# A change to a kernel

A Trainium2 kernel in raw Bass. Each change is traced through the code before it is run; then its result is given, and at the end why.

## The inputs

From the reference program:

~~~python
kernel_name = 'mk_hybrid_d2_jaxref_r8_b90b2f'
~~~

The reference program's inputs, by name, type and shape:

~~~text
L0_attn_a_x: float32 [8, 256, 128]
L0_attn_a_w_aq: float32 [128, 8, 128]
L0_attn_a_w_ak: float32 [128, 8, 128]
L0_attn_a_w_av: float32 [128, 8, 128]
L0_attn_a_w_ao: float32 [8, 128, 128]
L0_attn_b_Wq: float32 [128, 128]
L0_attn_b_bq: float32 [128]
L0_attn_b_Wk: float32 [128, 128]
L0_attn_b_bk: float32 [128]
L0_attn_b_Wv: float32 [128, 128]
L0_attn_b_bv: float32 [128]
L0_attn_b_Wp: float32 [128, 128]
L0_attn_b_bp: float32 [128]
L0_attn_b_Wo: float32 [128, 128]
L0_attn_b_bo: float32 [128]
L0_attn_b_u: float32 [1, 16, 1, 8]
L0_attn_b_v: float32 [1, 16, 1, 8]
L0_ffn_Wr: float32 [128, 8]
L0_ffn_br: float32 [8]
L0_ffn_W_up: float32 [4, 128, 341]
L0_ffn_b_up: float32 [4, 341]
L0_ffn_W_down: float32 [8, 341, 128]
L0_ffn_b_down: float32 [8, 128]
L1_attn_a_Wq: float32 [128, 128]
L1_attn_a_Wk: float32 [128, 128]
L1_attn_a_Wv: float32 [128, 128]
L1_attn_a_Wo: float32 [128, 128]
L1_attn_a_bo: float32 [128]
L1_attn_b_qkv_w: float32 [384, 128]
L1_attn_b_temperature: float32 [16, 1, 1]
L1_attn_b_proj_w: float32 [128, 128]
L1_attn_b_proj_b: float32 [128]
L1_ffn_gate_w: float32 [16, 128]
L1_ffn_expert_bias: float32 [16]
L1_ffn_w1: float32 [16, 128, 128]
L1_ffn_w2: float32 [16, 128, 128]
L1_ffn_w3: float32 [16, 128, 128]
L1_ffn_sw1: float32 [128, 128]
L1_ffn_sw2: float32 [128, 128]
L1_ffn_sw3: float32 [128, 128]
~~~

## The kernel

This version passes the check below. Parts that the changes do not touch are left out, as marked.

~~~python
from contextlib import ExitStack
import numpy as np
import concourse.bass as bass
from concourse import mybir
P = 128
BATCH, SEQ, DM = 8, 256, 128
TILES = BATCH * SEQ // P
PER = SEQ // P
EPS = 1e-5
BIG = 1e30
ALU = mybir.AluOpType
ACT = mybir.ActivationFunctionType
# ... lines 13 to 26 left out
def linker(engine, sem, start, passed=None):
# ... lines 28 to 35 left out
def wait_if(engine, sem, value):
    if not isinstance(value, int) or value > 0:
        engine.wait_ge(sem, value)
# ... lines 39 to 45 left out
    for it in range(PER):
        nc.vector.bn_stats(B["stats"][:, it, :], tile_of(X, PER * b + it)).then_inc(S["stats"], 1)
    wait_apart(dve, S["stats"], PER * b + PER, S["dve_passed"])
    for it in range(PER):
        nc.vector.bn_aggr(B["mv"][:, it, :], B["stats"][:, it, :]).then_inc(S["var"], 1)
def dve_standardise(nc, dve, S, B, X, b, reusable):
    dve.wait_ge(S["var"], PER * b + PER)
    dve.wait_ge(S["rstd"], b + 1)
    reusable()
    for it in range(PER):
        nc.vector.tensor_scalar(B["xn"][:, it, :], tile_of(X, PER * b + it), B["mv"][:, it, 0:1], B["rstd"][:, it:it + 1],
                                ALU.subtract, ALU.mult).then_inc(S["xn"], 1)
def pool_rstd(nc, pool, S, B, b):
    wait_apart(pool, S["var"], PER * b + PER, S["pool_passed"])
    nc.gpsimd.tensor_scalar(B["veps"][:], B["mv"][:, :, 1], EPS, None, ALU.add).then_inc(S["vareps"], 1)
    pool.wait_ge(S["vareps"], b + 1)
    nc.gpsimd.tensor_tensor(B["rstd"][:], B["veps"][:], B["mhalf"][:], ALU.pow).then_inc(S["rstd"], 1)
LN_SEMS = "dve_passed pool_passed stats var vareps rstd xn xn_T xT "
CHUNK = 512
CHUNKS = BATCH * SEQ // CHUNK
CT = CHUNK // P
def all_layernorm_buffers(sb):
    return dict(stats=sb("stats", [P, TILES, 6]), mv=sb("mv", [P, TILES, 2]), veps=sb("veps", [P, TILES]),
                mhalf=sb("mhalf", [P, TILES]), rstd=sb("rstd", [P, TILES]), xn=sb("xn", [P, TILES, DM]))
def nothing(c):
    pass
def dve_layernorm_all(nc, dve, S, B, X, after=nothing):
    def statistics(c):
        tiles = range(c * CT, (c + 1) * CT)
        for n in tiles:
            nc.vector.bn_stats(B["stats"][:, n, :], X[:, n, :]).then_inc(S["stats"], 1)
        for n in tiles:
            dve.wait_ge(S["stats"], n + 1)
            nc.vector.bn_aggr(B["mv"][:, n, :], B["stats"][:, n, :]).then_inc(S["var"], 1)
    def standardise(c):
        dve.wait_ge(S["rstd"], c + 1)
        for n in range(c * CT, (c + 1) * CT):
            xn = nc.vector.tensor_scalar(B["xn"][:, n, :], X[:, n, :], B["mv"][:, n, 0:1], B["rstd"][:, n:n + 1],
                                         ALU.subtract, ALU.mult)
        xn.then_inc(S["xn"], 1)
    statistics(0)
    for c in range(1, CHUNKS):
        statistics(c)
        standardise(c - 1)
        after(c - 1)
    standardise(CHUNKS - 1)
    after(CHUNKS - 1)
def pool_rstd_all(nc, pool, S, B):
    for c in range(CHUNKS):
        a = slice(c * CT, (c + 1) * CT)
        pool.wait_ge(S["var"], (c + 1) * CT)
        nc.gpsimd.tensor_scalar(B["veps"][:, a], B["mv"][:, a, 1], EPS, None, ALU.add).then_inc(S["vareps"], 1)
        pool.wait_ge(S["vareps"], c + 1)
        nc.gpsimd.tensor_tensor(B["rstd"][:, a], B["veps"][:, a], B["mhalf"][:, a], ALU.pow).then_inc(S["rstd"], 1)
def pe_router(nc, pe, S, B, ident, turned, zT, router_w, logits, loads, after=nothing):
    def route(c):
        if c == 0:
            pe.wait_ge(S["loaded"], 16 * loads)
        pe.wait_ge(S["zT"], c + 1)
        for n in range(c * CT, (c + 1) * CT):
            mm = nc.tensor.matmul(logits[:, n, :], zT[:, n * P:(n + 1) * P], router_w[:], start=True, stop=True)
        mm.then_inc(S["router"], 1)
        after(c)
    for c in range(CHUNKS):
        pe.wait_ge(S["xn"], c + 1)
        if c >= len(turned):
            pe.wait_ge(S["zT"], c + 1 - len(turned))
        for t in range(CT):
            mm = nc.tensor.transpose(turned[c % len(turned)][:, t, :], B["xn"][:, c * CT + t, :], ident[:])
        mm.then_inc(S["xn_T"], 1)
        if c:
            route(c - 1)
    route(CHUNKS - 1)
def act_router(nc, act, S, turned, zT, after=nothing):
    for c in range(CHUNKS):
        act.wait_ge(S["xn_T"], c + 1)
        nc.scalar.copy(zT[:, c * CHUNK:(c + 1) * CHUNK], turned[c % len(turned)][:].rearrange("p t c -> p (t c)")
                       ).then_inc(S["zT"], 1)
        after(c)
ALL_LN_SEMS = "stats var vareps rstd xn xn_T zT router "
WH, WD = 8, 128
DEPTH = 4
SCALE = 1.0 / WD
KEYS = [P * (it + 1) for it in range(PER)]
# ... lines 130 to 137 stand in the diff
    loaded = {name: ctx.enter_context(nc.semaphore(name)) for name in dict.fromkeys(signals.values())}
    return W, [(W[name][:], args[name], loaded[signals[name]]) for name in shapes], loaded
def wide_attention(nc, stage, X, ident, weights, loaded, x_rest_loaded, sp_beside, pool_beside, pool_last):
    with ExitStack() as ctx:
        def sb(name, shape, dt=F32):
            return ctx.enter_context(nc.sbuf_tensor(f"{stage}_{name}", shape, dt))
        def ps(name, shape, dt=F32):
            return ctx.enter_context(nc.psum_tensor(f"{stage}_{name}", shape, dt))
# ... lines 146 to 152 stand in the diff
        qk = sb("qk", [P, DEPTH, 2, SEQ])
        sneg = sb("sneg", [P, DEPTH, ALLK])
        nmax = sb("nmax", [P, DEPTH, PER])
        prob = sb("prob", [P, DEPTH, ALLK])
        total = sb("total", [P, DEPTH, PER])
# ... lines 158 to 176 stand in the diff
        def act_xT(act, b, par):
            wait_if(act, S["xn_T"], b + 1)
            wait_if(act, S["qk_mm"], WH * (b - 1))
            wait_if(act, S["v_mm"], 4 * (b - 1))
            nc.scalar.copy(xT[par][:], ps_x[:, 0:SEQ]).then_inc(S["xT"], 1)
        def pe_v(pe, b, par, i):
            wait_if(pe, S["xT"], b + 1)
# ... lines 184 to 191 stand in the diff
            wait_if(act, S["o"], WH * (b - 1))
            nc.scalar.copy(v[par][:, i // 2, (i % 2) * 512:(i % 2 + 1) * 512], ps_v[:]).then_inc(S["v"], 1)
        def first(b, h=0):
            return isinstance(b, int) and b == 0 and h == 0
        def pe_project(pe, b, par, h):
            n = WH * b + h
            if first(b, h):
                pe.wait_ge(loaded["qk_loaded"], 32)
            wait_if(pe, S["xT"], b + 1)
            wait_if(pe, S["by_cos"], n - 1)
            nc.tensor.matmul(ps_qk[h % 2][:, 0, :], wq[:, h, :], xT[par][:], start=True, stop=True)
            nc.tensor.matmul(ps_qk[h % 2][:, 1, :], wk[:, h, :], xT[par][:], start=True, stop=True).then_inc(S["qk_mm"], 1)
        def act_swap(act, b, par, h):
            n, d, half = WH * b + h, h % DEPTH, WD // 2
            wait_if(act, S["qk_mm"], n + 1)
            wait_if(act, S["by_sin"], n + 1 - DEPTH)
            nc.scalar.copy(swapped[0:half, d, :, :], ps_qk[h % 2][half:WD, :, :])
            nc.scalar.copy(swapped[half:WD, d, :, :], ps_qk[h % 2][0:half, :, :]).then_inc(S["swapped"], 1)
        def dve_rotate(dve, b, par, h):
            n, d = WH * b + h, h % DEPTH
            if first(b, h):
                dve.wait_ge(loaded["tables_loaded"], 32)
            wait_if(dve, S["swapped"], n + 1)
            wait_if(dve, S["qk"], n + 1 - DEPTH)
            def table(i):
                return rot[:, i:i + 1, :].to_broadcast([P, 2, SEQ])
            nc.vector.tensor_tensor(by_cos[:, d, :, :], ps_qk[h % 2][:], table(0), ALU.mult).then_inc(S["by_cos"], 1)
            nc.vector.tensor_tensor(by_sin[:, d, :, :], swapped[:, d, :, :], table(1), ALU.mult).then_inc(S["by_sin"], 1)
        def pool_rotate(pool, b, par, h):
            n, d = WH * b + h, h % DEPTH
            wait_if(pool, S["by_cos"], n + 1)
            wait_if(pool, S["by_sin"], n + 1)
            wait_if(pool, S["scores"], n + 1 - DEPTH)
            nc.gpsimd.tensor_tensor(qk[:, d, :, :], by_cos[:, d, :, :], by_sin[:, d, :, :], ALU.add).then_inc(S["qk"], 1)
        def pe_scores(pe, b, par, h):
            n, d = WH * b + h, h % DEPTH
            wait_if(pe, S["qk"], n + 1)
            wait_if(pe, S["sneg1"], n - 1)
            for it in range(PER):
                mm = nc.tensor.matmul(ps_s[h % 2][:, OFF[it]:OFF[it] + KEYS[it]], qk[:, d, 0, it * P:(it + 1) * P],
                                      qk[:, d, 1, 0:KEYS[it]], start=True, stop=True)
            mm.then_inc(S["scores"], 1)
        def dve_max(dve, b, par, h):
            n, d = WH * b + h, h % DEPTH
            wait_if(dve, S["scores"], n + 1)
            read = PER * (n + 1 - DEPTH)
            if not isinstance(read, int) or read > 0:
                wait_apart(dve, S["exp"], read, S["dve_passed"])
            for it in range(PER):
                a = slice(OFF[it], OFF[it] + KEYS[it])
                nc.vector.tensor_tensor_reduce(sneg[:, d, a], ps_s[h % 2][:, a], mask[:, a], -SCALE, BIG, ALU.add, ALU.min,
                                               nmax[:, d, it:it + 1]).then_inc(S[f"sneg{it}"], 1)
        def act_exp(act, b, par, h):
            n, d = WH * b + h, h % DEPTH
            wait_if(act, S["probn"], n + 1 - DEPTH)
            for it in range(PER):
                a = slice(OFF[it], OFF[it] + KEYS[it])
                wait_if(act, S[f"sneg{it}"], n + 1)
                nc.scalar.activation(prob[:, d, a], sneg[:, d, a], ACT.Exp, bias=nmax[:, d, it:it + 1], scale=-1.0,
                                     accum_out=total[:, d, it:it + 1]).then_inc(S["exp"], 1)
        def dve_normalise(dve, b, par, h):
            n, d = WH * b + h, h % DEPTH
            wait_if(dve, S["exp"], PER * n + PER)
            nc.vector.reciprocal(inv[:, d, :], total[:, d, :]).then_inc(S["inv"], 1)
            wait_if(dve, S["inv"], n + 1)
            wait_if(dve, S["p_tr"], n + 1 - DEPTH)
            for it in range(PER):
                a = slice(OFF[it], OFF[it] + KEYS[it])
                last = nc.vector.tensor_scalar(probn[:, d, a], prob[:, d, a], inv[:, d, it:it + 1], None, ALU.mult)
            last.then_inc(S["probn"], 1)
        BLOCKS = [(0, 0, 0), (1, 0, P), (1, 1, 2 * P)]
        def pe_transpose_p(pe, b, par, h):
            n, d = WH * b + h, h % DEPTH
            wait_if(pe, S["probn"], n + 1)
            wait_if(pe, S["pT"], n)
            for it, jt, col in BLOCKS:
                mm = nc.tensor.transpose(ps_p[:, col:col + P], probn[:, d, OFF[it] + jt * P:OFF[it] + (jt + 1) * P], ident[:])
            mm.then_inc(S["p_tr"], 1)
        def act_pT(act, b, par, h):
            n, d = WH * b + h, h % DEPTH
            wait_if(act, S["p_tr"], n + 1)
            wait_if(act, S["o"], n + 1 - DEPTH)
            nc.scalar.copy(pT[:, d, :], ps_p[:, 0:ALLK]).then_inc(S["pT"], 1)
# ... lines 275 to 314 stand in the diff
                    pe_values(pe, *head)
                for head in later(b, par, n, TURN):
                    pe_transpose_p(pe, *head)
                for head in later(b, par, n, MAX):
                    pe_scores(pe, *head)
                if has(b + 1) and n == 2:
                    pe_transpose_x(pe, b + 1)
# ... lines 322 to 335 stand in the diff
                    act_swap(act, *head)
                for head in later(b, par, n, MAX):
                    act_exp(act, *head)
                if has(b + 1) and n == 2:
                    act_xT(act, b + 1, 1 - par)
                if has(b + 1) and n >= 6:
                    for i in (0, 1):
                        act_v(act, b + 1, 1 - par, 2 * (n - 6) + i)
        def dve_turn(dve, b, par):
            for n in range(WH):
                for head in later(b, par, n, NORM):
                    dve_normalise(dve, *head)
                for head in later(b, par, n, MAX):
                    dve_max(dve, *head)
                for head in later(b, par, n, ROT):
                    dve_rotate(dve, *head)
                if has(b + 1) and n == 0:
                    if first(b):
                        dve.wait_ge(x_rest_loaded, 16)
                    dve_statistics(nc, dve, S, B, X, b + 1)
                if has(b + 1) and n == 1:
                    dve_standardise(nc, dve, S, B, X, b + 1, lambda: wait_if(dve, S["xn_T"], b + 1))
                if has(b - 1) and n == LAST:
                    dve_residual(dve, b - 1)
        def pool_turn(pool, b, par):
            for n in range(WH):
                for head in later(b, par, n, ROT):
                    pool_rotate(pool, *head)
                if has(b + 1) and n == 0:
                    pool_rstd(nc, pool, S, B, b + 1)
                if isinstance(b, int) and b == 1:
                    pool_beside(pool, n)
        def program(eng, turn):
            for b in range(-1, 2):
                turn(eng, b, b % 2)
            with eng.Fori(1, BATCH // 2 - 1) as pair:
                turn(eng, 2 * pair, 0)
                turn(eng, 2 * pair + 1, 1)
            for b in range(BATCH - 2, BATCH + 1):
                turn(eng, b, b % 2)
# ... lines 376 to 387 stand in the diff
                nc.gpsimd.memset(B["mhalf"][:], -0.5).then_inc(S["mhalf"], 1)
                pool.wait_ge(S["mhalf"], 1)
                program(pool, pool_turn)
                pool_last(pool)
            @block.sync
            def _(sp):
                sp_beside(sp)
        clear_semaphores(nc, S)
HEADS, HD = 16, 8
SLOT = 64
PAIRS = HEADS // 2
QUAD = 4
QUADS = HEADS // QUAD
GROUPS = HEADS // 2 * PER
KROWS = 6 * HD
COLS = 32
def group(n):
    quad, t, s = n // 4, n // 2 % 2, n % 2
    return quad, t, s, (QUAD * quad + s, QUAD * quad + s + 2)
def pair_of(t, quad, s):
    first = QUAD * quad + s
    return t[:, first:first + 3:2]
def narrow_constants(nc, ctx):
    shapes = {"q3": ([P, PER, HEADS, SLOT], BF16, 0.0), "k3": ([P, PER, HEADS, SLOT], BF16, 0.0),
              "qv3": ([P, PER, HEADS, SLOT], BF16, 0.0), "m3": ([P, PER, 2, SLOT], BF16, 0.0),
              "v1": ([P, PER, HEADS, COLS], F32, 1.0), "mhalf": ([P, PER], F32, -0.5),
              "half": ([P, 2 * PER], F32, 0.5), "ones": ([1, P], F32, 1.0)}
    made = {name: ctx.enter_context(nc.sbuf_tensor(name, shape, dt)) for name, (shape, dt, _) in shapes.items()}
    return made, [(made[name], value) for name, (_, _, value) in shapes.items()]
def narrow_weights(nc, ctx, stage, args):
    def sb(name, width, rows=P):
        return ctx.enter_context(nc.sbuf_tensor(f"{stage}_{name}", [rows, width], F32))
    W = {"wqkv": sb("wqkv", 3 * DM), "wo": sb("wo", DM), "bo": sb("bo", DM, 1)}
    loads = [(W["wqkv"][:, i * DM:(i + 1) * DM], args["w"][i]) for i in range(3)] + [
        (W["wo"][:], args["wo"]), (W["bo"][:], args["bo"].rearrange("(a n) -> a n", a=1))]
    if "b" in args:
        W |= {"bqkv": sb("bqkv", 3 * DM)}
        loads += [(W["bqkv"][:, i * DM:(i + 1) * DM], row_on_all(args["b"][i])) for i in range(3)]
    for name in ("u", "v", "bp", "temperature"):
        if name in args:
            W |= {name: sb(name, HEADS if name == "temperature" else DM)}
            loads.append((W[name][:], row_on_all(args[name])))
    if "wp" in args:
        W |= {"wp": sb("wp", DM), "embT": sb("embT", SEQ)}
        loads += [(W["wp"][:], args["wp"]), (W["embT"][:], args["embT"])]
    return W, loads
def narrow_attention(nc, stage, kind, X, ident, ident_bf, constants, weights, args):
    rel, causal, l2 = kind == "rel", kind == "causal", kind == "l2"
    exp_scale = 1.0 if l2 else float(1.0 / np.sqrt(np.float32(HD)))
    with ExitStack() as ctx:
        def sb(name, shape, dt=F32):
            return ctx.enter_context(nc.sbuf_tensor(f"{stage}_{name}", shape, dt))
        def ps(name, shape, dt=F32):
            return ctx.enter_context(nc.psum_tensor(f"{stage}_{name}", shape, dt))
        B = layernorm_buffers(sb) | {"mhalf": constants["mhalf"]}
        wqkv, wo, bo = (weights[name] for name in ("wqkv", "wo", "bo"))
        q3, k3, v1, ones = (constants[name] for name in ("q3", "k3", "v1", "ones"))
        qkv = sb("qkv", [P, TILES, 3 * DM])
        xT = sb("xT", [P, SEQ])
        qT = [sb(f"qT{i}", [P, PAIRS, SEQ], BF16) for i in range(2)]
        kT = [sb(f"kT{i}", [P, PAIRS, SEQ], BF16) for i in range(2)]
        qr = sb("qr", [P, PER, DM])
        kr = sb("kr", [P, PER, DM])
        nmax = sb("nmax", [P, PER, HEADS])
        pT = sb("pT", [P, PER, HEADS, SEQ])
        oU = sb("oU", [P, 2, 2, SEQ])
        rinv = sb("rinv", [P, PER, HEADS // 2])
        o = sb("o", [P, PER, DM])
        oT = sb("oT", [P, SEQ])
        ps_x = ps("ps_x", [P, 512])
        ps_o = ps("ps_o", [P, 2, SEQ])
        ps_t = [ps(f"ps_t{i}", [P, 512]) for i in range(2)]
        ps_n = [ps(f"ps_n{i}", [P, 2, SEQ]) for i in range(2)]
        ps_w = [ps(f"ps_w{i}", [P, 2, SEQ]) for i in range(2)]
        ps_m = ps_n[0][:].rearrange("p a i -> p (a i)").bitcast(BF16)[:, 0:SEQ]
        ps_tb = [t[:].bitcast(BF16).rearrange("p (c i) -> p c i", i=SEQ) for t in ps_t]
        S = semaphores(nc, stage, LN_SEMS + """sp_passed act_passed qkv_mm qkv
            q3 k3 q_hi k_hi v1 q_tr k_tr qT_a qT_b kT_a kT_b scores nmax pv oU turned rinv o o_tr oT r x dve_stack pool_stack""")
        if not rel:
            nrest = sb("nrest", [P, PER, HEADS])
# ... lines 468 to 482 left out
        if rel:
# ... lines 484 to 495 left out
            scr = nc.dram_tensor(f"{stage}_scr", [BATCH, HEADS, SEQ * (SEQ + 1)], F32)
            S |= semaphores(nc, stage, """pos_mm posn pos3 pos_tr prepare qv qu qv_hi qv3 qv_tr qvT_a qvT_b dve_stack_v pscores
                psb written0 written1 written2 written3 shifted0 shifted1 shifted2 shifted3 prob p_tr pT""")
# ... lines 499 to 502 left out
        def slots(t3, it, first, n, step=1):
            v = t3[:, it, :, :].rearrange("p h (s e) -> p h s e", e=HD)
            return v[:, :, first:first + (n - 1) * step + 1:step, :]
# ... lines 506 to 512 left out
        if rel:
            with nc.Block() as block:
                @block.tensor
                def _(pe):
                    for it in range(PER):
                        nc.tensor.matmul(ps_x[:, it * DM:(it + 1) * DM], embT[:, it * P:(it + 1) * P], wp[:], start=True,
# ... lines 519 to 528 left out
                def _(dve):
                    for it in range(PER):
                        dve.wait_ge(S["pos_mm"], PER)
                        nc.vector.tensor_tensor(posn[:, it, :], ps_x[:, it * DM:(it + 1) * DM], bp[:], ALU.add).then_inc(S["posn"], 1)
# ... lines 533 to 557 left out
                def _(act):
                    act.wait_ge(S["pos_tr"], 1)
                    nc.scalar.copy(posT[:, 0:PAIRS // 2, :], ps_tb[0])
        def pe_transpose_x(pe, b):
# ... lines 562 to 567 left out
            for it in range(PER):
                mm = nc.tensor.transpose(ps_x[:, it * P:(it + 1) * P], B["xn"][:, it, :], ident[:])
            mm.then_inc(S["xn_T"], 1)
        def pe_project(pe, b, groups_done=0):
            wait_if(pe, S["xT"], b + 1)
            if rel:
                wait_if(pe, S["qvT_a"], b)
                wait_if(pe, S["qvT_b"], b)
                wait_if(pe, S["pT"], groups_done)
# ... lines 577 to 579 left out
            for it in range(PER):
                nc.tensor.matmul(ps_t[it][:, 0:3 * DM], xT[:, it * P:(it + 1) * P], wqkv[:], start=True, stop=True
                                 ).then_inc(S["qkv_mm"], 1)
        def act_xT(act, b):
            wait_if(act, S["xn_T"], b + 1)
            wait_if(act, S["qkv_mm"], PER * b)
            nc.scalar.copy(xT[:], ps_x[:, 0:SEQ]).then_inc(S["xT"], 1)
        def act_qkv(act, b):
            for it in range(PER):
                wait_if(act, S["qkv_mm"], PER * b + it + 1)
                nc.scalar.copy(tile_of(qkv, PER * b + it), ps_t[it][:, 0:3 * DM]).then_inc(S["qkv"], 1)
# ... lines 591 to 636 left out
        def act_stack(act, b, *tiles):
            for it in tiles or range(PER):
                sources_ready(act, b, it, True)
                wait_apart(act, S["q_tr"], 2 * b, S["act_passed"])
                nc.scalar.copy(slots(q3, it, 0, 3), rep(q_source(b, it), 3)).then_inc(S["q_hi"], 1)
                wait_apart(act, S["k_tr"], 2 * b, S["act_passed"])
                nc.scalar.copy(slots(k3, it, 0, 2, 3), rep(k_source(b, it), 2))
                nc.scalar.copy(slots(k3, it, 5, 1), rep(k_source(b, it), 1)).then_inc(S["k_hi"], 1)
# ... lines 645 to 676 left out
        def copy_half(eng, h, dst):
            f = nc.scalar.copy if h == 0 else nc.vector.tensor_copy
            return f(dst[:, h * PAIRS // 2:(h + 1) * PAIRS // 2, :], ps_tb[h])
        def pe_transpose_q(pe, b, projected, groups_done=0):
            wait_if(pe, S["q3"], PER * b + PER)
            for h, e in enumerate("ab"):
                wait_if(pe, S["qkv"], PER * projected)
                if rel:
                    wait_if(pe, S["pT"], groups_done)
                pe_transpose(q3, h, S["q_tr"])
        def pe_transpose_k(pe, b, groups_done=0):
            wait_if(pe, S["k3"], PER * b + PER)
            for h, e in enumerate("ab"):
                wait_if(pe, S["qT_" + e], b + 1)
                if rel:
                    wait_if(pe, S["pT"], groups_done)
# ... lines 693 to 740 left out
        def act_mT(act, b):
            wait_if(act, S["m_tr"], b + 1)
            wait_if(act, S["scoresT"], GROUPS * b)
            nc.scalar.copy(mT[:], ps_m).then_inc(S["mT"], 1)
        def pe_scoresT(pe, b, par, n):
            quad, jt, s, hs = group(n)
# ... lines 747 to 750 left out
            q0 = P * jt if causal else 0
            rows = slice(SLOT * s, SLOT * s + KROWS)
            for r, h in enumerate(hs):
                nc.tensor.matmul(ps_w[s][:, r, q0:SEQ], kT[par][rows, h // 2, jt * P:(jt + 1) * P], qT[par][rows, h // 2, q0:SEQ],
# ... lines 755 to 759 left out
        def act_exp(act, b, n):
            quad, jt, s, hs = group(n)
            q0 = P * jt if causal else 0
            wait_if(act, S["scoresT"], GROUPS * b + n + 1)
            wait_if(act, S["pv"], QUADS * (b - 1) + quad + 1)
            nc.scalar.activation(pair_of(pT[:, jt, :, q0:SEQ], quad, s), ps_w[s][:, :, q0:SEQ], ACT.Exp,
                                 scale=exp_scale).then_inc(S["expd"], 1)
        def act_v1(act, b):
            wait_if(act, S["qkv"], PER * b + PER)
            wait_apart(act, S["pv"], QUADS * b, S["act_passed"])
            for it in range(PER):
                copied = nc.scalar.copy(v1[:, it, :, 0:HD], heads_of(tile_of(qkv, PER * b + it)[:, 2 * DM:3 * DM]))
            copied.then_inc(S["v1"], 1)
        def pe_values(pe, b, quad):
            wait_if(pe, S["pT" if rel else "expd"], GROUPS * b + 4 * quad + 4)
# ... lines 775 to 778 left out
            for jt in range(PER):
                q0 = P * jt if causal else 0
                for j in range(QUAD):
                    h = QUAD * quad + j
                    mm = nc.tensor.matmul(ps_o[COLS * j:COLS * (j + 1), quad % 2, q0:SEQ], v1[:, jt, h, :], pT[:, jt, h, q0:SEQ],
                                          start=jt == 0, stop=jt == PER - 1)
            mm.then_inc(S["pv"], 1)
        def act_oU(act, b, half):
            wait_if(act, S["pv"], QUADS * b + 2 * half + 2)
            wait_if(act, S["turned"], 2 * (b - 1) + half + 1)
            nc.scalar.copy(oU[:, half, :, :], ps_o[:]).then_inc(S["oU"], 1)
        def pe_turn_back(pe, b, half, projected):
            wait_if(pe, S["oU"], 2 * b + half + 1)
            wait_if(pe, S["x"], PER * b)
            wait_if(pe, S["xT"], projected)
            wait_if(pe, S["o"], 2 * b + half)
            for it in range(PER):
                for q in range(2):
                    mm = nc.tensor.transpose(ps_x[:, (2 * it + q) * P:(2 * it + q + 1) * P], oU[:, half, q, it * P:(it + 1) * P],
                                             ident[:])
            mm.then_inc(S["turned"], 1)
        def dve_divide(dve, b, half):
            wait_if(dve, S["turned"], 2 * b + half + 1)
            turned = ps_x[:].rearrange("p (i h c) -> p i h c", i=PER, c=COLS)
# ... lines 803 to 809 left out
        def pe_transpose_o(pe, b):
            wait_if(pe, S["o"], 2 * b + 2)
            for it in range(PER):
                mm = nc.tensor.transpose(ps_x[:, it * P:(it + 1) * P], o[:, it, :], ident[:])
            mm.then_inc(S["o_tr"], 1)
        def act_oT(act, b):
            wait_if(act, S["o_tr"], b + 1)
            wait_if(act, S["r"], PER * b)
            nc.scalar.copy(oT[:], ps_x[:, 0:SEQ]).then_inc(S["oT"], 1)
        def pe_output(pe, b):
            wait_if(pe, S["oT"], b + 1)
            for it in range(PER):
                out = ps_x[:, SEQ + it * P:SEQ + (it + 1) * P]
                nc.tensor.matmul(out, oT[:, it * P:(it + 1) * P], wo[:], start=True, stop=False)
                nc.tensor.matmul(out, ones[:], bo[:], start=False, stop=True).then_inc(S["r"], 1)
        def dve_residual(dve, b):
            wait_if(dve, S["r"], PER * b + PER)
            for it in range(PER):
                x = tile_of(X, PER * b + it)
                nc.vector.tensor_tensor(x, ps_x[:, SEQ + it * P:SEQ + (it + 1) * P], x, ALU.add).then_inc(S["x"], 1)
# ... lines 830 to 835 left out
        def act_stack_v(act, b):
            for it in range(PER):
                wait_if(act, S["qv"], PER * b + it + 1)
                wait_if(act, S["qv_tr"], 2 * b)
                nc.scalar.copy(slots(qv3, it, 0, 3), rep(qv[:, it, :], 3)).then_inc(S["qv_hi"], 1)
# ... lines 841 to 844 left out
        def pe_transpose_v(pe, b, groups_done):
            wait_if(pe, S["qv3"], PER * b + PER)
            wait_if(pe, S["pT"], groups_done)
# ... lines 848 to 865 left out
        def act_psb(act, b, n):
# ... lines 867 to 870 left out
            nc.scalar.copy(psb[:, k, s:QUAD:2, 1:SEQ + 1], ps_w[s][:]).then_inc(S["psb"], 1)
# ... lines 872 to 880 left out
        def act_prob(act, b, n):
            quad, it, s, hs = group(n)
            wait_if(act, S["nmax"], GROUPS * b + n + 1)
            wait_if(act, S["p_tr"], GROUPS * b + n - 3)
# ... lines 885 to 888 left out
        def pe_transpose_p(pe, b, n, before, turn):
# ... lines 890 to 894 left out
            wait_if(pe, S["pT"], GROUPS * b + n - 1)
            for r in range(2):
                for jt in range(PER):
                    mm = nc.tensor.transpose(ps_t[n % 2][:, (2 * r + jt) * P:(2 * r + jt + 1) * P],
                                             prob[:, n % 4, r, jt * P:(jt + 1) * P], ident[:])
            mm.then_inc(S["p_tr"], 1)
        def dve_pT(dve, b, n):
            quad, it, s, hs = group(n)
            wait_if(dve, S["p_tr"], GROUPS * b + n + 1)
            wait_if(dve, S["pv"], QUAD * (b - 1) + quad + 1)
            dst = pT[:, :, QUAD * quad + s:QUAD * quad + s + 3:2, it * P:(it + 1) * P].rearrange("p j r i -> p r j i")
            nc.vector.tensor_copy(dst, ps_t[n % 2][:].rearrange("p (r j i) -> p r j i", r=2, j=PER)).then_inc(S["pT"], 1)
# ... lines 907 to 913 left out
        def sp_read(sp, b, quad):
# ... lines 915 to 917 left out
            if not isinstance(b, int) or b > 0:
# ... lines 919 to 923 left out
        def min_batch(b):
            return min(b, BATCH) if isinstance(b, int) else b
        def has(b):
            return not isinstance(b, int) or 0 <= b < BATCH
        if not rel:
# ... lines 929 to 957 left out
            def act_turn(act, b, par):
                for n in range(GROUPS):
# ... lines 960 to 963 left out
                    if has(b - 1) and n == 1:
                        act_oT(act, b - 1)
# ... lines 966 to 981 left out
            def dve_turn(dve, b, par):
                for n in range(GROUPS):
# ... lines 984 to 989 left out
                    if has(b - 1) and n == 3:
                        dve_residual(dve, b - 1)
# ... lines 992 to 1013 left out
        else:
            LAG, POS = 3, 3
            TURN_V, PROJECT, TURN_Q, TURN_K = 2, 8, 12, 14
            def later(b, n, lag):
                first = (b, n - lag) if n >= lag else (b - 1, GROUPS + n - lag)
                return [first] if has(first[0]) else []
            def pe_turn(pe, b, par):
                projected = min_batch(b + 3)
                before = {}
                def turned():
                    count = GROUPS * b + n - LAG
                    return min(max(count, 0), GROUPS * BATCH) if isinstance(b, int) else count
                for n in range(GROUPS):
# ... lines 1027 to 1039 left out
                    for c, g in later(b, n, LAG):
                        pe_transpose_p(pe, c, g, before.pop(g % 2, None), b)
                    for c, g in later(b + 1, n, POS):
# ... lines 1043 to 1058 left out
            def act_turn(act, b, par):
                for n in range(GROUPS):
# ... lines 1061 to 1074 left out
                    for c, g in later(b + 1, n, POS):
# ... lines 1076 to 1080 left out
                    if has(b - 1) and n == 9:
                        act_oT(act, b - 1)
                    if has(b) and n == 13:
                        act_oU(act, b, 0)
            def dve_turn(dve, b, par):
                for n in range(GROUPS):
# ... lines 1087 to 1107 left out
                    for c, g in later(b, n, LAG):
# ... lines 1109 to 1113 left out
                    if has(b - 1) and n == 12:
                        dve_residual(dve, b - 1)
# ... lines 1116 to 1127 left out
        def program(eng, turn):
            for b in range(-2, 2):
                turn(eng, b, b % 2)
            with eng.Fori(1, BATCH // 2 - 1) as pair:
                turn(eng, 2 * pair, 0)
                turn(eng, 2 * pair + 1, 1)
            for b in range(BATCH - 2, BATCH + 1):
# ... lines 1135 to 1154 left out
def token_choice_ffn(nc, stage, X, ident, args, out=None):
    E, ALL = EXPERTS1, EXPERTS1 + 1
    with ExitStack() as ctx:
        def sb(name, shape, dt=F32):
            return ctx.enter_context(nc.sbuf_tensor(f"{stage}_{name}", shape, dt))
        def ps(name, shape, dt=F32):
            return ctx.enter_context(nc.psum_tensor(f"{stage}_{name}", shape, dt))
        B = all_layernorm_buffers(sb)
        zT = sb("zT", [P, BATCH * SEQ])
# ... lines 1164 to 1176 left out
        total = sb("total", [P, TILES])
# ... lines 1178 to 1181 left out
        ps_l = ps("ps_l", [P, TILES, E])
        ps_a = [ps(f"ps_a{i}", [P, CHUNK]) for i in range(2)]
        ps_b = [ps(f"ps_b{i}", [P, CHUNK]) for i in range(2)]
        ps_y = [ps(f"ps_y{i}", [P, CT, P]) for i in range(2)]
        turned = [ps("turned", [P, CT, P])]
        S = semaphores(nc, stage, ALL_LN_SEMS + """cleared loaded logits step exps gates weights0 weights1
# ... lines 1188 to 1194 left out
        def dve_choose(dve):
            dve.wait_ge(S["logits"], 1)
            dve.wait_ge(S["cleared"], 3)
            dve.wait_ge(S["loaded"], 32)
# ... lines 1199 to 1211 left out
        def dve_softmax(dve):
# ... lines 1213 to 1217 left out
            link(nc.vector.tensor_reduce(total[:], masked[:], AX.X, ALU.add))
            link(nc.vector.reciprocal(total[:], total[:]))
            link(nc.vector.tensor_tensor(gate[:, :, 1:ALL], masked[:], wide(total), ALU.mult))
        def act_logits(act):
            act.wait_ge(S["router"], CHUNKS)
            nc.scalar.copy(logits[:], ps_l[:]).then_inc(S["logits"], 1)
# ... lines 1224 to 1255 left out
        def act_experts(act, e, ks):
            for k in ks:
                for c in range(CHUNKS):
                    if isinstance(e, int) and e + k == 1 and c == 2:
# ... lines 1260 to 1276 left out
        def dve_experts(dve, e, ks):
            before = (e + ks[0] - 1, 0, CHUNKS - 1)
            for k in ks:
                for c in range(CHUNKS):
# ... lines 1281 to 1283 left out
                    if isinstance(e, int) and e + k == 1 and c == 0:
                        dve_softmax(dve)
        def pe_shared(pe):
# ... lines 1287 to 1290 left out
            pe_router(nc, pe, S, B, ident, turned, zT, gw, ps_l, 2, after)
# ... lines 1292 to 1310 left out
        with nc.Block() as block:
# ... lines 1312 to 1343 left out
            def _(sp):
                sp.dma_start(gw[:], args["gate"]).then_inc(S["loaded"], 16)
                sp.dma_start(bias[:], row_on_all(args["expert_bias"])).then_inc(S["loaded"], 16)
# ... lines 1347 to 1363 left out
CAP = BATCH * SEQ // EXPERTS0
# ... lines 1365 to 1373 left out
def expert_choice_ffn(nc, stage, X, ident, reloaded, args):
    E = EXPERTS0
    with ExitStack() as ctx:
        def sb(name, shape, dt=F32):
            return ctx.enter_context(nc.sbuf_tensor(f"{stage}_{name}", shape, dt))
        def ps(name, shape, dt=F32):
            return ctx.enter_context(nc.psum_tensor(f"{stage}_{name}", shape, dt))
        B = all_layernorm_buffers(sb)
        zT = sb("zT", [P, BATCH * SEQ])
# ... lines 1383 to 1385 left out
        earlier = sb("earlier", [P, P])
# ... lines 1387 to 1429 left out
        z_d = nc.dram_tensor(f"{stage}_z", [BATCH * SEQ, DM], F32)
        x_d = nc.dram_tensor(f"{stage}_x", [BATCH * SEQ, DM], F32)
        ps_x = [ps(f"ps_x{i}", [P, CT, P]) for i in range(2)]
        ps_l = ps("ps_l", [P, 512])
        ps_h = ps("ps_h", [P, HALVES, 5])
        ps_m = [[ps(f"ps_m{i}{j}", [P, 2, CAP]) for j in range(2)] if i else [ps_l[:].rearrange("p (t c) -> p t c", c=CAP),
                ps("ps_m01", [P, 2, CAP])] for i in range(2)]
        ps_d = ps("ps_d", [P, HALVES, DM])
        ps_lt = ps_l[:, 0:TILES * E].rearrange("p (n e) -> p n e", e=E)
        ps_xa, ps_xb = (t[:].rearrange("p t c -> p (t c)") for t in ps_x)
        S = semaphores(nc, stage, ALL_LN_SEMS + """cleared loaded weights stored step exps shifted_logits probs V
# ... lines 1441 to 1447 left out
        with nc.Block() as block:
            @block.sync
            def _(sp):
# ... lines 1451 to 1453 left out
                for dst, src in small:
                    sp.dma_start(dst, src).then_inc(S["loaded"], 16)
# ... lines 1456 to 1470 left out
                sp.wait_ge(S["loaded"], 16 * len(small))
# ... lines 1472 to 1478 left out
            def _(act):
                act_router(nc, act, S, ps_x, zT)
# ... lines 1481 to 1483 left out
            def _(pe):
                pe_router(nc, pe, S, B, ident, ps_x, zT, wr, ps_lt, SMALL)
                pe.wait_ge(S["probs"], 1)
                nc.tensor.transpose(ps_xa[:, 0:P], flat(prob), ident[:]).then_inc(S["V"], 1)
# ... lines 1488 to 1496 left out
                nc.tensor.transpose(ps_xa[:, P:2 * P], slot[:], ident[:]).then_inc(S["V"], 1)
            @block.vector
            def _(dve):
                dve_layernorm_all(nc, dve, S, B, X)
                link = linker(dve, S["step"], 0)
                dve.wait_ge(S["loaded"], 16 * SMALL)
# ... lines 1503 to 1599 left out
        def pe_transpose_xg(pe, e):
            pe.wait_ge(S[f"gather{e % GATHERS}"], 16 * HALVES * (e // GATHERS + 1))
            wait_if(pe, S["xgT"], e - 1)
            for half in range(HALVES):
                mm = nc.tensor.transpose(ps_x[e % 2][:, half, :], xg[:, e % GATHERS, half, :], ident[:])
# ... lines 1605 to 1642 left out
        with nc.Block() as block:
# ... lines 1644 to 1684 left out
            def _(act):
                def copy_xgT(e):
                    act.wait_ge(S["xg_T"], e + 1)
                    wait_if(act, S["up"], 2 * (e - 1))
                    nc.scalar.copy(xgT[:, e % 2, :], ps_x[e % 2][:, 0:HALVES, :].rearrange("p h c -> p (h c)")
# ... lines 1690 to 1710 left out
def network(nc, A, out):
    with ExitStack() as ctx:
        X = ctx.enter_context(nc.sbuf_tensor("X", [P, TILES, DM], F32))
        ident = ctx.enter_context(nc.sbuf_tensor("ident", [P, P], F32))
# ... lines 1715 to 1725 left out
        rel_args = {"w": [A["Wq"], A["Wk"], A["Wv"]], "b": [A["bq"], A["bk"], A["bv"]], "wo": A["Wo"], "bo": A["bo"],
                    "wp": A["Wp"], "bp": A["bp"], "u": A["u"], "v": A["v"], "embT": A["embT"]}
        causal_args = {"w": [A["aWq"], A["aWk"], A["aWv"]], "wo": A["aWo"], "bo": A["abo"]}
        l2_args = {"w": [A["qkv"][:, i * DM:(i + 1) * DM] for i in range(3)], "wo": A["proj"], "bo": A["proj_b"],
# ... lines 1730 to 1733 left out
        wide, wide_loads, wide_loaded = wide_weights(nc, wide_ctx, {
            "wq": A["w_aq"], "wk": A["w_ak"], "wv": A["w_av"], "wo": A["w_ao"], "rot": A["rotary"], "mask": A["wide_mask"]})
        with nc.Block() as block:
# ... lines 1737 to 1744 left out
            def _(pool):
                nc.gpsimd.memset(ident[:], 0.0).then_inc(cleared, 1)
                pool.wait_ge(cleared, 1)
                nc.gpsimd.affine_select(out=ident[:], in_=ident[:], compare_op=ALU.not_equal, fill=1.0, base=0,
                                        pattern=[[-1, P]], channel_multiplier=1)
        def ffn0(stage):
            expert_choice_ffn(nc, stage, X, ident, reloaded, {k: A[k] for k in ("Wr", "br", "W_up", "b_up", "W_down", "b_down", "same",
                                                                       "earlier", "numbers", "iota", "steps")})
        def ffn1(stage, out=None):
            args = {"gate": A["gate_w"], "expert_bias": A["expert_bias"], "w": A["experts"]}
            token_choice_ffn(nc, stage, X, ident, args, out)
# ... lines 1756 to 1760 left out
        def pool_narrow_constants(pool, n):
            assert len(to_set) <= WH
# ... lines 1763 to 1780 left out
        def attend(stage, kind, **args):
            narrow_attention(nc, stage, kind, X, ident, ident_bf, constants, narrow[stage][0], args)
        with wide_ctx:
            wide_attention(nc, "a0", X, ident, wide, wide_loaded, x_rest_loaded, sp_narrow_weights, pool_narrow_constants,
# ... lines 1785 to 1796 left out
def tables():
    pos = np.arange(SEQ, dtype=np.float32)
    half = WD // 2
# ... lines 1800 to 1803 left out
    tri = np.where(np.arange(P)[:, None] < np.arange(P)[None, :], np.float32(-BIG * WD), np.float32(0.0)).astype(np.float32)
    wide_mask = np.concatenate([tri, np.zeros((P, P), np.float32), tri], axis=1)
    idx = np.arange(DM // 2, dtype=np.float32)
    inv = (np.float32(1.0) / np.power(np.float32(10000.0), np.float32(2.0) * idx / np.float32(DM))).astype(np.float32)
    ang = (pos[:, None] * inv[None, :]).astype(np.float32)
# ... lines 1809 to 1811 left out
    earlier = (same * (r[:, None] < r[None, :])).astype(np.float32)
# ... lines 1813 to 1816 left out
def kernel(**inputs):
# ... lines 1818 to 1822 left out
    host = {
        "x": a["L0_attn_a_x"].reshape(BATCH * SEQ, DM),
# ... lines 1825 to 1845 left out
    out = nc.dram_tensor("out", [BATCH * SEQ, DM], F32, kind="ExternalOutput").ap()
    network(nc, A, out)
    result = run_bass_kernel_spmd(nc, [arrays], core_ids=[0])
    return result.results[0]["out"].reshape(BATCH, SEQ, DM)
~~~

## The check

Each version is built for the chip and then run in the instruction-level simulator with its race detector on. The run must end, and the outputs must be finite and agree with the reference within bounds. A version can fail by a data race, a semaphore race, a deadlock, NaN or inf, wrong values, a read of memory that it has not written, or a refusal by the build. The simulator fills memory that was never written with NaN and refuses most reads of bytes that still belong to an earlier tile.

## Change 1, to the kernel above

~~~diff
--- before.py
+++ after.py
@@ -130,8 +130,8 @@
 OFF = [0, P]
 ALLK = sum(KEYS)
 def wide_weights(nc, ctx, args):
-    shapes = {"wv": [P, WH * WD], "wq": [P, WH, WD], "wk": [P, WH, WD], "rot": [P, 2, SEQ], "mask": [P, ALLK],
-              "wo": [P, WH, DM]}
+    shapes = {"wv": [P, WH * WD], "wo": [P, WH, DM], "wq": [P, WH, WD], "wk": [P, WH, WD], "rot": [P, 2, SEQ],
+              "mask": [P, ALLK]}
     signals = {"wv": "wv_loaded", "wq": "qk_loaded", "wk": "qk_loaded", "rot": "tables_loaded", "mask": "tables_loaded",
                "wo": "wo_loaded"}
     W = {name: ctx.enter_context(nc.sbuf_tensor(f"wide_{name}", shape, F32)) for name, shape in shapes.items()}
@@ -146,7 +146,9 @@
         B = layernorm_buffers(sb)
         wq, wk, wv, wo, rot, mask = (weights[name] for name in ("wq", "wk", "wv", "wo", "rot", "mask"))
         xT = [sb(f"xT{i}", [P, SEQ]) for i in range(2)]
-        v = [sb(f"v{i}", [P, PER, WH * WD]) for i in range(2)]
+        wvT = sb("wvT", [P, WH, DM])
+        wvo = sb("wvo", [P, WH * DM])
+        v = [sb(f"v{i}", [P, PER, WH * DM]) for i in range(2)]
         swapped = sb("swapped", [P, DEPTH, 2, SEQ])
         by_cos = sb("by_cos", [P, DEPTH, 2, SEQ])
         by_sin = sb("by_sin", [P, DEPTH, 2, SEQ])
@@ -158,19 +160,41 @@
         inv = sb("inv", [P, DEPTH, PER])
         probn = sb("probn", [P, DEPTH, ALLK])
         pT = sb("pT", [P, DEPTH, ALLK])
-        oT = [sb(f"oT{i}", [P, WH, SEQ]) for i in range(2)]
-        ps_x = ps("ps_x", [P, 512])
         ps_qk = [ps(f"ps_qk{i}", [P, 2, SEQ]) for i in range(2)]
         ps_v = ps("ps_v", [P, 512])
+        ps_x = ps_v
         ps_s = [ps(f"ps_s{i}", [P, 512]) for i in range(2)]
         ps_p = ps("ps_p", [P, 512])
-        ps_o = ps("ps_o", [P, 512])
+        ps_o = [ps(f"ps_o{i}", [P, DM]) for i in range(PER)]
         S = semaphores(nc, stage, LN_SEMS + """mhalf v_mm v qk_mm swapped by_cos by_sin qk scores sneg0 sneg1
-            exp total inv probn p_tr pT o oT r x""")
+            exp total inv probn p_tr pT o x wv_tr wvT wvo_mm wvo""")
+        HALF = WH // 2
+        def pe_merge(pe):
+            pe.wait_ge(loaded["wv_loaded"], 16)
+            for i in range(2):
+                for h in range(HALF * i, HALF * (i + 1)):
+                    mm = nc.tensor.transpose(ps_qk[i][:].rearrange("p a q -> p (a q)")[:, (h % HALF) * DM:(h % HALF + 1) * DM],
+                                             wv[:, h * WD:(h + 1) * WD], ident[:])
+                mm.then_inc(S["wv_tr"], 1)
+            pe.wait_ge(loaded["wo_loaded"], 16)
+            for i in range(2):
+                pe.wait_ge(S["wvT"], i + 1)
+                for h in range(HALF * i, HALF * (i + 1)):
+                    mm = nc.tensor.matmul(ps_s[i][:, (h % HALF) * DM:(h % HALF + 1) * DM], wvT[:, h, :], wo[:, h, :], start=True,
+                                          stop=True)
+                mm.then_inc(S["wvo_mm"], 1)
+        def act_merge(act):
+            for i in range(2):
+                act.wait_ge(S["wv_tr"], i + 1)
+                nc.scalar.copy(wvT[:, HALF * i:HALF * (i + 1), :].rearrange("p h c -> p (h c)"),
+                               ps_qk[i][:].rearrange("p a q -> p (a q)")).then_inc(S["wvT"], 1)
+            for i in range(2):
+                act.wait_ge(S["wvo_mm"], i + 1)
+                nc.scalar.copy(wvo[:, 512 * i:512 * (i + 1)], ps_s[i][:]).then_inc(S["wvo"], 1)
         def pe_transpose_x(pe, b):
             wait_if(pe, S["xn"], PER * b + PER)
             wait_if(pe, S["xT"], b)
-            wait_if(pe, S["x"], PER * (b - 2))
+            wait_if(pe, S["v"], 4 * b)
             for it in range(PER):
                 mm = nc.tensor.transpose(ps_x[:, it * P:(it + 1) * P], B["xn"][:, it, :], ident[:])
             mm.then_inc(S["xn_T"], 1)
@@ -184,8 +208,8 @@
             wait_if(pe, S["v"], 4 * b + i)
             it, c = i // 2, i % 2
             if first(b, i):
-                pe.wait_ge(loaded["wv_loaded"], 16)
-            nc.tensor.matmul(ps_v[:], xT[par][:, it * P:(it + 1) * P], wv[:, c * 512:(c + 1) * 512], start=True,
+                pe.wait_ge(S["wvo"], 2)
+            nc.tensor.matmul(ps_v[:], xT[par][:, it * P:(it + 1) * P], wvo[:, c * 512:(c + 1) * 512], start=True,
                              stop=True).then_inc(S["v_mm"], 1)
         def act_v(act, b, par, i):
             wait_if(act, S["v_mm"], 4 * b + i + 1)
@@ -275,40 +299,27 @@
         def pe_values(pe, b, par, h):
             n, d = WH * b + h, h % DEPTH
             wait_if(pe, S["pT"], n + 1)
-            wait_if(pe, S["oT"], n)
             if h == 0:
                 wait_if(pe, S["v"], 4 * b + 4)
-            nc.tensor.matmul(ps_o[:, 0:SEQ], v[par][:, 0, h * WD:(h + 1) * WD], pT[:, d, 0:SEQ], start=True, stop=False)
-            nc.tensor.matmul(ps_o[:, P:SEQ], v[par][:, 1, h * WD:(h + 1) * WD], pT[:, d, SEQ:ALLK], start=False,
-                             stop=True).then_inc(S["o"], 1)
-        def act_oT(act, b, par, h):
-            n = WH * b + h
-            wait_if(act, S["o"], n + 1)
-            if h == 0:
-                wait_if(act, S["r"], PER * (b - 1))
-            nc.scalar.copy(oT[par][:, h, :], ps_o[:, 0:SEQ]).then_inc(S["oT"], 1)
-        def pe_out(pe, b, par, prepared):
-            wait_if(pe, S["oT"], WH * b + WH)
-            wait_if(pe, S["xT"], prepared)
-            if first(b):
-                pe.wait_ge(loaded["wo_loaded"], 16)
-            for it in range(PER):
-                for h in range(WH):
-                    mm = nc.tensor.matmul(ps_x[:, SEQ + it * P:SEQ + (it + 1) * P], oT[par][:, h, it * P:(it + 1) * P],
-                                          wo[:, h, :], start=h == 0, stop=h == WH - 1)
-                mm.then_inc(S["r"], 1)
+                wait_if(pe, S["x"], PER * b)
+            for it, jt, col in BLOCKS:
+                mm = nc.tensor.matmul(out_of(it), pT[:, d, col:col + P], v[par][:, jt, h * DM:(h + 1) * DM],
+                                      start=h == 0 and jt == 0, stop=h == WH - 1 and it == jt)
+            mm.then_inc(S["o"], 1)
+        def out_of(it):
+            return ps_o[it][:]
         def dve_residual(dve, b):
-            wait_if(dve, S["r"], PER * b + PER)
+            wait_if(dve, S["o"], WH * b + WH)
             for it in range(PER):
                 x = tile_of(X, PER * b + it)
-                nc.vector.tensor_tensor(x, ps_x[:, SEQ + it * P:SEQ + (it + 1) * P], x, ALU.add).then_inc(S["x"], 1)
+                nc.vector.tensor_tensor(x, out_of(it), x, ALU.add).then_inc(S["x"], 1)
         def has(b):
             return not isinstance(b, int) or 0 <= b < BATCH
         def later(b, par, n, lag):
             first = (b, par, n - lag) if n >= lag else (b - 1, 1 - par, WH + n - lag)
             return [first] if has(first[0]) else []
         ROT, MAX, NORM, TURN, VALUES = 1, 3, 4, 5, 6
-        LAST = 6
+        LAST = 5
         def pe_turn(pe, b, par):
             for n in range(WH):
                 for head in later(b, par, n, VALUES):
@@ -322,14 +333,10 @@
                 if has(b + 1) and n >= 6:
                     for i in (0, 1):
                         pe_v(pe, b + 1, 1 - par, 2 * (n - 6) + i)
-                if has(b - 1) and n == LAST:
-                    pe_out(pe, b - 1, 1 - par, min(b + 2, BATCH) if isinstance(b, int) else b + 2)
                 if has(b):
                     pe_project(pe, b, par, n)
         def act_turn(act, b, par):
             for n in range(WH):
-                for head in later(b, par, n, VALUES):
-                    act_oT(act, *head)
                 for head in later(b, par, n, TURN):
                     act_pT(act, *head)
                 for head in later(b, par, n, ROT):
@@ -376,12 +383,14 @@
         with nc.Block() as block:
             @block.tensor
             def _(pe):
+                pe_merge(pe)
                 program(pe, pe_turn)
             @block.vector
             def _(dve):
                 program(dve, dve_turn)
             @block.scalar
             def _(act):
+                act_merge(act)
                 program(act, act_turn)
             @block.gpsimd
             def _(pool):
~~~

### Trace

1. The hunks, in order.
- `wide_weights`: `wo` moves to second place in `shapes`; shapes, names and signals are unchanged, but SBUF order and load order change.
- Buffers: `wvT` [P,8,128] and `wvo` [P,1024] are new; `v` keeps its size because WD = DM = 128.
- PSUM and semaphores: `oT` goes; `ps_x` becomes an alias of `ps_v`; `ps_o` becomes two [P,128] tensors; `oT` and `r` leave the semaphore list, and `wv_tr wvT wvo_mm wvo` join it.
- `pe_merge` and `act_merge` are new, using `ps_qk` and `ps_s`.
- `pe_transpose_x` waits on `v` instead of `x`; `pe_v` reads `wvo`.
- `pe_values` accumulates the output directly; `act_oT` and `pe_out` go; `dve_residual` waits on `o`.
- `LAST` goes from 6 to 5; turn calls are removed; the merge calls are added.

2. Load order. `[(W[name][:], args[name], loaded[signals[name]]) for name in shapes]` pairs destination, source and semaphore by name, so reordering cannot cross them. The names of `loaded` come from `signals`, which is untouched. The consumer of `wide_loads` is left out.

3. SBUF. `oT` gave up 2·8·256·4 = 16384 bytes per partition; `wvT` and `wvo` take 4096 each. The total falls by 8 KiB.

4. Merge algebra. Is the transposition the right way round? `wv[:, h*WD:(h+1)*WD]` is [c,d]; transposed it is [d,c] in `wvT[:, h, :]`. The product with rhs `wo[:, h, :]` [d,m] is lhsT.T @ rhs = Wv_h·Wo_h, [c,m]. It lands at columns (h%4)·128 of `ps_s[h//4]` and is copied to `wvo[:, 512*i:...]`, hence at h·128. `v` is then x·Wv_h·Wo_h at `h * DM`. This matches the old sum over heads, reassociated in fp32.

5. Merge operands. `ident` is read by PE at block start, before any chain through pool exists. It is made by `affine_select`, with no increment, in an earlier `nc.Block()`. Does the block end order that? In the rel branch `nc.scalar.copy(posT[:, 0:PAIRS // 2, :], ps_tb[0])` likewise ends its block without an increment and its result serves the later block; that is only a hint that block ends order such work, since PE's wait for `qvT_a`, a later ACT increment, covers that copy too. `wv` and `wo` have waits of 16 each, one DMA per semaphore.

6. Merge handshakes. PE: transposes into `ps_qk[0]`, `ps_qk[1]`, `wv_tr` 1, 2. ACT: waits 1, 2, copies, `wvT` 1, 2. PE: waits `wvT` 1, 2, fills `ps_s[0]`, `ps_s[1]`, `wvo_mm` 1, 2. ACT: copies, `wvo` 1, 2. No step needs another engine, so no cycle. Each output is 128 columns inside one 512-column bank. These transposes and the `start=True, stop=True` matmuls never continue an open sum.

7. Bank reuse after merging. `pe_project(0,0)` overwrites `ps_qk[0]`; PE has already waited `wvT` ≥ 2, the increments of both reads. `pe_scores(0,0)` overwrites `ps_s[0]`; in turn -1 at n = 6, `pe_v(0, i=0)` executed `pe.wait_ge(S["wvo"], 2)`, covering both ACT reads of `ps_s` as well as the writes of `wvo`.

8. The shared bank `ps_x = ps_v`. Can a transposition overwrite values not yet copied? For b = 1, turn 0, n = 2: the wait is `v` ≥ 4, all four copies of batch 0. ACT makes those in turn -1, n = 6 and 7. Then `act_xT` reads and gives `xT` = 2; `pe_v(1,0)` waits `xT` ≥ 2 and `v` ≥ 4; the next ones wait `v` ≥ 5, 6, 7. For batch 7, transposed in turn 6, the wait is 28 = 4·7. Write and read alternate in every case, hence no ACT/PE collision in this bank. For b = 0 the waits are zero and nothing precedes.

9. `v[par]` reuse. `act_v` waits `o` ≥ 8(b-1). `o` still rises once per head. For batch 2 in turn 1, n = 6, the wait is 8; PE reached `o` = 8 with head (0,7) in turn 1, n = 5. The slot is free and the supply comes first.

10. `pe_values` blocks. `BLOCKS` gives (0,0,0), (1,0,128), (1,1,256). `pT[:, d, col:col+P]` is [key, query], the correct lhsT for out [query, m]; `v[par][:, jt, h*DM:...]` has the matching keys. Row tile 0 starts at h = 0 and stops at h = 7; row tile 1 starts at (h = 0, jt = 0) and stops at (h = 7, jt = 1).

11. Two open groups: do `ps_o0` and `ps_o1` share a bank? Both stay open over eight heads. The Trainium skill's PSUM page says a `first_mm` clears the written bits of the whole 2 KiB bank over its quadrants. If the two 512-byte tensors were packed, starting tile 1 at h = 0 would clear tile 0's bits, and head 1 would overwrite head 0. Six full banks precede them: `ps_qk` 2, `ps_v` 1, `ps_s` 2, `ps_p` 1. With a bank each, the total is exactly eight.

12. Evidence on placement. In `expert_choice_ffn`, the 40-byte `ps_h` [P,HALVES,5] is followed by full-bank `ps_m01` [P,2,256]; plain byte packing would make a 256-column half cross a bank. That kernel passes, so small tensors are not simply followed byte by byte. The account of the bump allocator is disjoint bank ranges for tensors with overlapping lifetimes. Both point to one bank each, so the clearing stays inside each tensor. The allocator itself is not printed, and this remains the chief risk.

13. Residual against the next batch. `dve_residual(b)` waits `o` ≥ 8b+8. PE's first write for batch b waits `x` ≥ 2b at h = 0. Batch 0: none. Batch 1: `x` ≥ 2. Batch 7: `x` ≥ 14. Both reads finish before either new start. `later` yields h = 0 only at n = 6, and the Fori body uses the same values symbolically.

14. Does that wait deadlock? Turn 1: PE at n = 5 issues values (0,7), transposition (1,0), scores (1,2), projection (1,5), then blocks at n = 6 for `x` ≥ 2. DVE at n = 5 needs `exp` of (1,1), scores (1,2) and `swapped` for (1,4). PE supplied (1,2) at n = 5 and projection (1,4) at n = 4; ACT swaps (1,4) at its n = 5, after `act_pT(1,0)`, whose `p_tr` PE supplied at n = 5. DVE then runs the residual with `o` = 8. With `LAST` left at 6, DVE would have needed scores (1,3), which PE issues only after the blocked values; moving to 5 avoids that. In turn 8, n = 5, `o` reaches 64 and residual 7 runs.

15. Removed waits. `oT` guarded the single old `ps_o`; its reader is gone. `r` guarded old `oT` slots and the output. `S["x"], PER * (b - 2)` guarded the upper half of the old `ps_x`, no longer used for output. `wo_loaded` is now waited in `pe_merge`. `act_pT` still waits `o`, incremented after all three matmuls reading `pT`; matmuls complete in program order by the TensorE page.

16. Weighing. No printed line produces a race, a cycle or an unwritten read. The riskiest access is the pair of interleaved accumulations in `ps_o`; separate banks close it, supported by step 12, and `wait_if(pe, S["x"], PER * b)` closes its reuse. On the chip, packing would give wrong values. The forecast is a pass.

Verdict before the run: it passes the check (chance of passing: 83 in 100).

### Result

The version passed the check. It also gave the right result on a Trainium2 chip.

## Why change 1 passed

A near version failed with a data race:

~~~text
PsumBankConflict: PSUM bank conflict (core 0): PE WRITE(a0_ps_o0) and the earlier DVE READ(a0_ps_o0) both use PSUM bank 6, partitions 0-31, and nothing orders them: the earlier instruction is DVE instruction #128 and engine PE is only synchronized with DVE instructions through #125.
Prior Instruction I-1330 : DVE TensorTensor wait:S[a0_o]>=8 out=[dt.float32@X_set:[[2048, 128], [1, 128]]] in=[dt.float32@a0_ps_o0_set:[[256, 128], [1, 128]], dt.float32@X_set:[[2048, 128], [1, 128]]] op=AluOpType.add  update:S[a0_x]++1
[cut]
~~~

From that version to this one:

~~~diff
--- before.py
+++ after.py
@@ -166,5 +166,5 @@
         ps_s = [ps(f"ps_s{i}", [P, 512]) for i in range(2)]
         ps_p = ps("ps_p", [P, 512])
-        ps_o = [ps(f"ps_o{i}", [P, 2, DM]) for i in range(PER)]
+        ps_o = [ps(f"ps_o{i}", [P, DM]) for i in range(PER)]
         S = semaphores(nc, stage, LN_SEMS + """mhalf v_mm v qk_mm swapped by_cos by_sin qk scores sneg0 sneg1
             exp total inv probn p_tr pT o x wv_tr wvT wvo_mm wvo""")
@@ -302,16 +302,16 @@
             if h == 0:
                 wait_if(pe, S["v"], 4 * b + 4)
-                wait_if(pe, S["x"], PER * (b - 1))
+                wait_if(pe, S["x"], PER * b)
             for it, jt, col in BLOCKS:
-                mm = nc.tensor.matmul(out_of(par, it), pT[:, d, col:col + P], v[par][:, jt, h * DM:(h + 1) * DM],
+                mm = nc.tensor.matmul(out_of(it), pT[:, d, col:col + P], v[par][:, jt, h * DM:(h + 1) * DM],
                                       start=h == 0 and jt == 0, stop=h == WH - 1 and it == jt)
             mm.then_inc(S["o"], 1)
-        def out_of(par, it):
-            return ps_o[it][:, par, :]
-        def dve_residual(dve, b, par):
+        def out_of(it):
+            return ps_o[it][:]
+        def dve_residual(dve, b):
             wait_if(dve, S["o"], WH * b + WH)
             for it in range(PER):
                 x = tile_of(X, PER * b + it)
-                nc.vector.tensor_tensor(x, out_of(par, it), x, ALU.add).then_inc(S["x"], 1)
+                nc.vector.tensor_tensor(x, out_of(it), x, ALU.add).then_inc(S["x"], 1)
         def has(b):
             return not isinstance(b, int) or 0 <= b < BATCH
@@ -320,5 +320,5 @@
             return [first] if has(first[0]) else []
         ROT, MAX, NORM, TURN, VALUES = 1, 3, 4, 5, 6
-        LAST = 6
+        LAST = 5
         def pe_turn(pe, b, par):
             for n in range(WH):
@@ -364,5 +364,5 @@
                     dve_standardise(nc, dve, S, B, X, b + 1, lambda: wait_if(dve, S["xn_T"], b + 1))
                 if has(b - 1) and n == LAST:
-                    dve_residual(dve, b - 1, 1 - par)
+                    dve_residual(dve, b - 1)
         def pool_turn(pool, b, par):
             for n in range(WH):
~~~

The tightest place is reuse of `ps_o` between batches. PE accumulates batch b there for eight heads, DVE reads it in `dve_residual`, then PE starts the next batch. At h = 0, `wait_if(pe, S["x"], PER * b)` demands 2 for batch 1 and 14 for batch 7, so both earlier residual reads are complete. `LAST = 5` lets DVE supply those counts without needing anything that PE issues after its wait at n = 6.

The near version gave each batch parity its own half, `[P, 2, DM]`, and waited only for `PER * (b - 1)`. That is 0 for batch 1. Its DVE instruction I-1330 waits for `a0_o` >= 8, so it is batch 0's residual read of `a0_ps_o0`. The message names only the tensor, bank 6 and partitions 0-31 for the PE write, but it must be one of batch 1's, into the other half: batch 0's writes are done when `o` reaches 8, and batch 2's wait for `x` >= 2. Different columns do not help: the Trainium skill's PSUM page makes bank × quadrant the unit of collision, and the message applies the same unit.

Each residual tile has its own `ps_o[it]`. Two accumulation groups stay open together and each starts itself over all 128 partitions, so with these starts they also need separate banks. The pass supports that placement, but the allocator is not printed.

The trace in hindsight. The forecast was right. Step 13 decided it: `x` ≥ 2 for batch 1 and ≥ 14 for batch 7 recount correctly, and this is the wait whose weaker form raced. Step 14's schedule also recounts, with values (0,7) at n = 5 and h = 0 at n = 6. Step 12 is partly a guess: `HALVES` and `CAP` are not printed as numbers, and the bump allocator account it borrows describes Tile, while this kernel is raw Bass. Step 5 inferred block-end ordering from another block. The results settle both doubts for this kernel: `ident` is ready for the merge, and the paired `ps_o` sums come out right. Step 16 ranked the bank placement above the reuse wait, though the near failure was at the reuse.

To carry over. When PSUM accumulation moves into a tensor that another engine drains, check that the first write of the next round waits for every read of that bank, since alternate column halves give no protection. Then check that the draining engine can reach those reads without needing anything that the waiting engine issues after its wait.
